# A change to a kernel

A Trainium2 kernel in raw Bass. Each change is traced through the code before it is run; then its result is given, and at the end why.

## The inputs

The reference program's inputs, by name, type and shape:

~~~text
x: float32 [16, 256, 256]
itok_B_0_6: int32 [16]
L0_cond_down_w: float32 [8, 256, 128]
L0_cond_down_b: float32 [8, 128]
L0_cond_up_w: float32 [8, 128, 256]
L0_cond_up_b: float32 [8, 256]
L0_cond_ln_g: float32 [8, 256]
L0_cond_ln_b: float32 [8, 256]
L0_ffn_gate_w: float32 [256, 8]
L0_ffn_gate_b: float32 [8]
L0_ffn_sh_w1: float32 [256, 1024]
L0_ffn_sh_b1: float32 [1024]
L0_ffn_sh_w2: float32 [1024, 256]
L0_ffn_sh_b2: float32 [256]
L0_ffn_ew1: float32 [8, 256, 1024]
L0_ffn_eb1: float32 [8, 1024]
L0_ffn_ew2: float32 [8, 1024, 256]
L0_ffn_eb2: float32 [8, 256]
~~~

## The kernel

This version passes the check below. Parts that the changes do not touch are left out, as marked.

~~~python
import itertools
from contextlib import ExitStack
import concourse.bass as bass
from concourse import mybir
F32 = mybir.dt.float32
F16 = mybir.dt.float16
BF16 = mybir.dt.bfloat16
I32 = mybir.dt.int32
U32 = mybir.dt.uint32
ALU = mybir.AluOpType
ACT = mybir.ActivationFunctionType
AX = mybir.AxisListType
B, S, D = 16, 256, 256
NE, I = 8, 1024
P = 128
NP = B // 2
TS = 256
NF = 2 * B * S // TS
NX = NF - 1 + NE
HS = TS // 2
CAP = B * S + TS
ROWS = NE * CAP + TS
RH = 2 * D + 8
EXPMASK = 0x7F800000
TINY = 1e-30
NOWHERE = 1 << 20
NM = NE + 4
FIRST = -7
NS = 4 * NP
def base(p):
    return 7 * p // 2 + FIRST
def at(s, o):
    return [p for p in range(NP) if s - base(p) == o]
def then(s, o):
    return [p for p in range(NP) if s - base(p) == o + (p < NP - 2)]
UNITS = [(NE, 0), (NE, 1)] + [(r, m) for r in range(NE) for m in range(2)]
NU = len(UNITS)
EARLY = 4
PT = 2
PACE = 6
MIX = NF + 1 - (NX - NF)
TILE = list(range(MIX)) + [k for j in range(NX - NF) for k in ((NF + j, MIX + j) if j < NX - NF - 1 else (NF + j,))]
READ = MIX - (NX - MIX) - 1
DONE = 23
def blocks(n):
    return 2 if TILE[n] < NF else 1
def cell(k, n):
    return slice(k * NX + TILE[n], k * NX + TILE[n] + 1)
def upto(n):
    return sum(blocks(k) for k in range(n))
def seen(p, hi):
    return p + 1 + (p > 0 or hi == 4)
def turns(p):
    return 16 * 4 * len(range(p % 3 + (3 if p % 3 < PT else 0), p + 1, 3))
def late(n, c, d):
    return [u for u in range(EARLY, NU) if 4 * n + c - PACE * (u - EARLY) == d]
def adaln_moe(nc, x, xt, ids, wpack, vecs, gnb, gate_w, gate_b, w1, w2, b1, b2, out):
    ctx = ExitStack()
    with ctx:
        def sb(name, shape, dt):
            return ctx.enter_context(nc.sbuf_tensor(name, shape, dt))
        def sem(name):
            return ctx.enter_context(nc.semaphore(name))
        xs_d = nc.dram_tensor("xs_rows", (ROWS, RH // 2), I32, kind="Internal").ap()
        wreg = sb("wreg", [P, NE * 4096], F32)
        hf = sb("hf", [P, 4, 512], F32)
        hh = sb("hh", [P, 2, 4096], F16)
        hl = sb("hl", [P, 2, 4096], F16)
        stage = sb("stage", [P, 2, 2048], F32)
        xT16 = sb("xT16", [P, 3, 2048], F16)
        b2w = sb("b2w", [P, 2, 2, D], F32)
        b2t = sb("b2t", [P, 3, D], F32)
        b2s = sb("b2s", [P, D], F32)
        prm = sb("prm", [P, NE + 1, 16], F32)
        prmr = sb("prmr", [P, NE, 16], F32)
        prme = sb("prme", [P, 3, 16], F32)
        ident = sb("ident", [P, P], F32)
        b1t = sb("b1t", [P, NE + 1, 8], F32)
        mxa = sb("mxa", [P, NM], F32)
        sm = sb("sm", [P, 20], F32)
        xgm = sb("xgm", [P, 6, 2, 4], F32)
        wsel = sb("wsel", [P, 4, 3, 2], F32)
        etab = sb("etab", [1, 5 * NX + 2 * NE], I32)
        we = wreg[:, :].bitcast(F16)
        weu = we.rearrange("p (e m h n) -> p e m h n", e=NE, m=2, h=2)
        wsh = weu[:, NE - 1, :, :, :]
        def carve(first, end, *sizes):
            ends = list(itertools.accumulate(sizes, initial=first))
            assert ends[-1] <= end, (ends[-1], end)
            return [wreg[:, a:a + n] for a, n in zip(ends, sizes)]
        SLOT = [4096 * i for i in range(NE + 1)]
# ... lines 92 to 107 left out
        gw = gw_.rearrange("p (k e) -> p k e", k=2)
        gwh = gwh_.bitcast(F16).rearrange("p (k n) -> p k n", k=2)
        idt = idt_[0:1, :].bitcast(I32)
        ups = ups_.rearrange("p (s d) -> p s d", s=3)
        gbs = gbs_.rearrange("p (s q d) -> p s q d", s=4, q=2)
        yb = yb_.rearrange("p (r b n) -> p r b n", r=2, b=2)
        ones, tri = ones_.bitcast(F16), tri_.bitcast(F16)
        Mp = Mp_.bitcast(F16).rearrange("p (r k e) -> p r k e", r=2, e=NE)
        base16 = base_.bitcast(F16)[0:1, 0:32].rearrange("p (i e) -> p i e", e=NE)
        Lg, MX, EX = (a.rearrange("p (r i e) -> p r i e", r=2, e=NE) for a in (Lg_, MX_, EX_))
        ix8 = ix_.bitcast(U32).rearrange("p (r i e) -> p r i e", r=2, e=NE)
        MQ = MQ_.rearrange("p (r i q e) -> p r i q e", r=2, q=2, e=NE)
        PQ = PQ_.rearrange("p (i q e) -> p i q e", q=2, e=NE)
        pos = pos_.bitcast(I32).rearrange("p (r i q) -> p r i q", r=3, q=2)
        rw = rw_.rearrange("p (k i) -> p k i", i=4)
        xr = xr_.bitcast(F16).rearrange("p (r i n) -> p r i n", r=3, n=RH)
        acc = acc_.rearrange("p (r i d) -> p r i d", r=6, d=D)
        zpad = zpad_.bitcast(F16).rearrange("p (j n) -> p j n", j=2)
        ltri = ltri_[0:1, :].rearrange("p (a b) -> p a b", b=NE)
        lw, eq = (a[0:1, :].rearrange("p (a b) -> p a b", b=NE) for a in (lw_, eq_))
        t3 = t3_[0:1, :].rearrange("p (k n) -> p k n", n=NX)
        ge = ge_[0:1, :].rearrange("p (a b) -> p a b", b=32)
        tg = tg_[0:1, :].rearrange("p (a b) -> p a b", b=NE)
        H = [ctx.enter_context(nc.psum_tensor(f"H{i}", [P, 512], F32)) for i in range(4)]
        Y = [ctx.enter_context(nc.psum_tensor(f"Y{i}", [P, 512], F32)) for i in range(2)]
        U = ctx.enter_context(nc.psum_tensor("U", [P, 512], F32))
        Z = ctx.enter_context(nc.psum_tensor("Z", [P, 512], F32))
        XS, XI, XM = sm[:, 0:1], sm[:, 1:2], sm[:, 2:3]
        HI_, TMP, WI, HB = sm[:, 3:4], sm[:, 4:5], sm[:, 5:6], sm[:, 6:7]
        XN, GM, TMP2 = sm[:, 7:8], sm[:, 8:9], sm[:, 9:10]
        small_max = sm[0:NM, 10:11]
        GS, GI, LS = sm[:, 11:12], sm[:, 14:15], sm[:, 15:16]
        M = H[3]
        LG = M[:, 0:64].rearrange("p (i n) -> p i n", i=4)
        RANK = M[:, 64:96].rearrange("p (i e) -> p i e", e=NE)
        COUNT = U[:, 0:NE]
        MX0 = H[2]
        def z_of(b):
            return (H[0] if b == 1 else Z)[:, 0:256]
        def u_of(b):
            return {1: H[1], 3: H[2]}.get(b, U)
        def tn_of(b):
            return Y[b % 2][:, :].rearrange("p (k t) -> p k t", k=2)
        def cols_of(b):
            return slice(b % 2 * 256, b % 2 * 256 + 256)
        def bound(u):
            return {0: M, 1: Y[1], 3: Z}.get(u, U)[:, 0:P]
        def part(u):
            return sm[:, 16 + u % 2:17 + u % 2]
        def leading(ap):
            return ap.bitcast(BF16)[:, 1::2]
        def scale_of(u):
            return sm[:, 12 + u % 2:13 + u % 2]
        def unit_dst(u):
            rank, m = UNITS[u]
            return wsh[:, m, :, :] if rank == NE else weu[:, rank, m, :, :]
        def xT16_of(p):
            return xT16[:, p % 3, :].rearrange("p (a t) -> p a t", a=4)
        def xTe_of(n):
            return xT16[:, (0, 0, 2)[n % 3], (n % 3 == 1) * 1024:(n % 3 == 1) * 1024 + 1024].rearrange("p (a t) -> p a t", a=4)
        b2f = xT16[:, 1, 0:1024].bitcast(F32).rearrange("p (j d) -> p j d", j=2)
        hhw = hh[:, 1, 2048:3072].bitcast(F32).rearrange("p (j d) -> p j d", j=2)
        hlw = hl[:, 1, 2048:3072].bitcast(F32).rearrange("p (j d) -> p j d", j=2)
        def yo_of(n):
            return (hhw, hlw)[n % 2]
        def acc_of(b):
            return acc[:, b // 2 % 6, 2 * (b % 2):2 * (b % 2) + 2, :]
        def yb_of(b):
            return yb[:, b // 2 % 2, b % 2, :]
        def bc(ap, shape):
            return ap.broadcast_to(shape)
        d_small, d_ids, d_sc, d_add, d_pad = (sem("d_" + n) for n in ("small", "ids", "sc", "add", "pad"))
        d_b2s = sem("d_b2s")
        d_x = [sem(f"d_x{i}") for i in range(12)]
        d_xT, d_wp, d_up = ([sem(f"d_{n}{i}") for i in range(3)] for n in ("xT", "wp", "up"))
        d_gb = [sem(f"d_gb{i}") for i in range(4)]
        d_tr = [sem(f"d_tr{i}") for i in range(3)]
        d_row = [sem(f"d_row{i}") for i in range(3)]
        d_out = [sem(f"d_out{i}") for i in range(6)]
        d_st = [sem(f"d_st{i}") for i in range(2)]
        d_xe, d_b2 = ([sem(f"d_{n}{i}") for i in range(3)] for n in ("xe", "b2"))
        d_me = [sem(f"d_me{i}") for i in range(6)]
        a_prm = sem("a_prm")
        p_tn, a_xt, v_xt = sem("p_tn"), sem("a_xt"), sem("v_xt")
        p_mxr, p_mxb, p_sum, p_cnt = (sem("p_" + n) for n in ("mxr", "mxb", "sum", "cnt"))
        p_z, p_up, p_lg, p_rank, p_h, p_y = (sem("p_" + n) for n in ("z", "up", "lg", "rank", "h", "y"))
        pe_h, pe_y = sem("pe_h"), sem("pe_y")
        a_z, a_n, a_xh, a_ex, a_g, a_hh, a_sum, a_high = (sem("a_" + n) for n in ("z", "n", "xh", "ex", "g", "hh", "sum", "high"))
        ae_g, ae_prm, ae_b2 = sem("ae_g"), sem("ae_prm"), sem("ae_b2")
        v_own = sem("v_own")
        v_mxs, v_mxd, v_xs, v_gate, v_const, v_zpad = (sem("v_" + n) for n in ("mxs", "mxd", "xs", "gate", "const", "zpad"))
        v_y, v_rs, v_t, v_xl, v_L, v_M, v_sc, v_pos, v_meta = (sem("v_" + n) for n in ("y", "rs", "t", "xl", "L", "M", "sc", "pos", "meta"))
        v_lo, v_acc, v_scale, v_low, v_ptab, v_etab, v_ord, v_tot = (sem("v_" + n) for n in ("lo", "acc", "scale", "low", "ptab", "etab", "ord", "tot"))
        ve_lo, v_yo, v_sel = (sem("v_" + n) for n in ("elo", "yo", "sel"))
        q_set, q_ident, q_tri, q_iota = (sem("q_" + n) for n in ("set", "ident", "tri", "iota"))
        q_xb, q_xn, q_acc, q_tok, q_b2 = (sem("q_" + n) for n in ("xb", "xn", "acc", "tok", "b2"))
        q_root, v_var = sem("q_root"), sem("v_var")
        out_rows = out.rearrange("b s d -> (b s) d")
        def scattered(eng):
            for i in range(3):
                eng.wait_ge(d_row[i], 16 * 8 * len(range(i, NP, 3)))
        def stored(eng):
            for i in range(6):
                eng.wait_ge(d_out[i], 32 * len(range(i, NP, 6)))
        def stage_source(w, m, u):
            dst = stage[:, u % 2, :]
            if m == 0:
                return w.rearrange("a (k p) n -> p (a k) n", p=P), dst.rearrange("p (k n) -> p k n", k=2)
            return w.rearrange("a (k p) n -> p (a k) n", p=P), dst.rearrange("p (k n) -> p k n", k=8)
        def sync_program(sp):
            def load_x(b):
                if b >= 12:
                    sp.wait_ge(d_out[b // 2 % 6], 32)
                sp.dma_start(acc_of(b), x[b].rearrange("(j p) d -> p j d", p=P)).then_inc(d_x[b % 12], 16)
            def load_xT(b):
                if b >= 3:
                    sp.wait_ge(p_z, b - 2)
                sp.dma_start(xT[:, b % 3, :], xt[b].rearrange("p k n -> p (k n)")).then_inc(d_xT[b % 3], 16)
            def load_adapter(b):
                if b >= 3:
                    sp.wait_ge(p_up, b - 2)
                    sp.wait_ge(q_xb, b - 2)
                r = sp.value_load(idt[0:1, b:b + 1], min_val=0, max_val=NE - 1)
                sp.dma_start(wpk[:, b % 3, :], wpack[bass.ds(r, 1), :, :].rearrange("a p n -> p (a n)")).then_inc(d_wp[b % 3], 16)
                sp.dma_start(ups[:, b % 3, :], vecs[bass.ds(r, 1), 0:D].broadcast_to([P, D])).then_inc(d_up[b % 3], 16)
            def load_gb(b):
                if b >= 4:
                    sp.wait_ge(q_xn, b - 3)
                r = sp.value_load(idt[0:1, b:b + 1], min_val=0, max_val=NE - 1)
                sp.dma_start(gbs[:, b % 4, :, :].rearrange("p q d -> p (q d)"), vecs[bass.ds(r, 1), D:3 * D].broadcast_to([P, 2 * D])).then_inc(d_gb[b % 4], 16)
            def turn_rows(p):
                sp.wait_ge(v_xl, p + 1)
                if p >= 3:
                    sp.wait_ge(p_h, 8 * (p - 2))
                    sp.wait_ge(p_lg, p - 2)
                for i in range(4):
                    sp.dma_start_transpose(xT16_of(p)[:, :, i * P:(i + 1) * P], xr[:, p % 3, i, 0:2 * D]).then_inc(d_tr[p % 3], 16)
            def load_stage(u):
                rank, m = UNITS[u]
                if u == 2:
                    sp.wait_ge(v_ord, 1)
                sp.wait_ge(v_low, u - 1)
                e = sp.value_load(etab[0:1, 5 * NX + NE + rank:5 * NX + NE + rank + 1], min_val=0, max_val=NE - 1)
                src, dst = stage_source((w1, w2)[m][bass.ds(e, 1), :, :], m, u)
                sp.dma_start(dst, src).then_inc(d_st[u % 2], 16)
            def store_out(b):
                sp.wait_ge(v_acc, b + 1)
                sp.dma_start(out[b].rearrange("(j p) d -> p j d", p=P), acc_of(b)).then_inc(d_out[b // 2 % 6], 16)
            def pad(e):
                r = sp.value_load(etab[0:1, 5 * NX + e:5 * NX + e + 1], min_val=0, max_val=ROWS - TS)
                sp.dma_start(xs_d[bass.ds(r, TS), :].rearrange("(j p) n -> p j n", p=P), zpad[:, :, :].bitcast(I32)).then_inc(d_pad, 16)
            def load_rows(n):
# ... lines 260 to 262 left out
                if n < 3:
                    sp.wait_ge(p_h, 8 * (NP - 1))
                    sp.wait_ge(p_lg, NP - 1)
                else:
                    sp.wait_ge(pe_h, 4 * (n - 2))
                nr = blocks(n) * P
                r = sp.value_load(etab[0:1, cell(1, n)], min_val=0, max_val=ROWS - TS)
                sp.dma_start_transpose(xTe_of(n)[:, :, 0:nr], xs_d[bass.ds(r, nr), 0:D].bitcast(F16)).then_inc(d_xe[n % 3], 16)
                if n >= 6:
                    sp.wait_ge(d_add, 16 * upto(n - 5))
                sp.dma_start(xgm[:, n % 6, 0:blocks(n), :], xs_d[bass.ds(r, nr), D:RH // 2].bitcast(F32).rearrange("(j p) d -> p j d", p=P)).then_inc(d_me[n % 6], 16)
                if n >= 3:
                    sp.wait_ge(q_b2, upto(n - 2) + n - 2)
                e = sp.value_load(etab[0:1, cell(0, n)], min_val=0, max_val=NE - 1)
                sp.dma_start(b2t[:, n % 3, :], b2[bass.ds(e, 1), :].broadcast_to([P, D])).then_inc(d_b2[n % 3], 16)
# ... lines 278 to 301 left out
            for s in range(NS):
# ... lines 303 to 318 left out
                for p in at(s, 6):
                    if p >= PT:
                        turn_rows(p)
                if s >= 6 and s % 2 == 0:
                    store_out((s - 6) // 2)
                if s == 0:
# ... lines 325 to 335 left out
            for n in range(NX + 1):
                if n + 2 < NX:
                    load_rows(n + 2)
                for c in range(4):
                    for u in late(n, c, -8):
                        load_stage(u)
            sp.wait_ge(d_add, 16 * upto(NX))
        def gpsimd_program(pool):
            pool.memset(ident[:, :], 0.0).then_inc(q_set, 1)
# ... lines 345 to 364 left out
            def root(p, lo=0, hi=4):
                pool.wait_ge(v_var, seen(p, hi))
                pool.tensor_tensor(rs[:, p % 2, 1, lo:hi], rs[:, p % 2, 0, lo:hi], half[:, lo:hi], ALU.pow).then_inc(q_root, 1)
            def rows(b):
                pool.wait_ge(v_t, b + 1)
                y = yb_of(b).rearrange("p (j d) -> p j d", j=2)
                pool.tensor_tensor(y, y, bc(gbs[:, b % 4, 1:2, :], [P, 2, D]), ALU.add).then_inc(q_xn, 1)
            def residual(b):
                pool.wait_ge(q_xn, b + 1)
                pool.tensor_tensor(acc_of(b), acc_of(b), yb_of(b).rearrange("p (j d) -> p j d", j=2), ALU.add).then_inc(q_acc, 1)
            def tokens(p):
                if p >= 3:
                    pool.wait_ge(d_row[p % 3], 16 * 8 * (p // 3))
                pool.iota(xr[:, p % 3, :, 2 * D + 6:RH].bitcast(I32), pattern=[[P, 4], [0, 1]], base=512 * p, channel_multiplier=1).then_inc(q_tok, 1)
            def scatter(p, i):
                pool.wait_ge(v_pos, p + 1)
                pool.wait_ge(v_meta, p + 1)
                pool.wait_ge(v_xl, p + 1)
                pool.wait_ge(q_tok, p + 1)
                for q in range(2):
                    pool.indirect_dma_start(xs_d, bass.IndirectOffsetOnAxis(pos[:, p % 3, i, q:q + 1], 0), xr[:, p % 3, i, :].bitcast(I32), None).then_inc(d_row[p % 3], 16)
            xb(0)
            xb(1)
            root(0, 0, 2)
            root(0, 2, 4)
            rows(0)
            rows(1)
            xb(2)
            xb(3)
            root(1)
            residual(0)
            residual(1)
            tokens(0)
            for s in range(NS):
                for p in at(s, 3):
                    root(p)
                for p in at(s, 5):
                    rows(2 * p)
                    rows(2 * p + 1)
                for p in at(s, 0):
                    xb(2 * p)
                for p in at(s, 1):
                    xb(2 * p + 1)
                for p in at(s, 6):
                    residual(2 * p)
                    residual(2 * p + 1)
                    tokens(p)
                for p in range(NP):
                    for i in range(4):
                        if s == base(p) + (11 + i if p < NP - 2 else 10 + i // 2):
                            scatter(p, i)
            def weigh_bias(n):
                pool.wait_ge(v_sel, n + 1)
                pool.wait_ge(d_b2[n % 3], 16 * (n // 3 + 1))
                if n >= 2:
                    pool.wait_ge(v_yo, n - 1)
                for j in range(blocks(n)):
                    pool.tensor_scalar(b2w[:, n % 2, j, :], b2t[:, n % 3, :], wsel[:, n % 4, 0, j:j + 1], None, ALU.mult).then_inc(q_b2, 1)
                pool.wait_ge(q_b2, upto(n + 1) + n)
                pool.wait_ge(ae_b2, upto(n + 1))
                w = b2w[:, n % 2, 0:blocks(n), :]
                pool.tensor_tensor(w, w, b2f[:, 0:blocks(n), :], ALU.add).then_inc(q_b2, 1)
            def add_rows(n):
                pool.wait_ge(v_yo, n + 1)
                if n:
                    pool.wait_ge(d_add, 16 * upto(n))
                for j in range(blocks(n)):
                    pool.indirect_dma_start(out_rows, bass.IndirectOffsetOnAxis(xgm[:, n % 6, j, 3:4].bitcast(I32), 0), yo_of(n)[:, j, :],
                                            None, bounds_check=B * S - 1, oob_is_err=False, compute_op=ALU.add).then_inc(d_add, 16)
            weigh_bias(0)
            stored(pool)
            for n in range(1, NX):
                weigh_bias(n)
                add_rows(n - 1)
            add_rows(NX - 1)
        def scalar_program(act):
            def load_shared(m):
                src, dst = stage_source((w1, w2)[m][NE:NE + 1, :, :], m, m)
                act.dma_start(dst, src).then_inc(d_st[m], 16)
            load_shared(0)
            for dst, src in ((gnb_t[:, :], gnb.rearrange("t e (a c) -> (t e a) c", c=32)),
                             (b1t[:, :, :], b1),
                             (gw[:, :, :], gate_w.rearrange("(k p) e -> p k e", p=P)),
                             (gb[:, :], gate_b.rearrange("(a e) -> a e", a=1).broadcast_to([P, NE]))):
                act.dma_start(dst, src, allow_slow_non_contiguous=True).then_inc(d_small, 16)
            for b in range(2):
                act.dma_start(acc_of(b), x[b].rearrange("(j p) d -> p j d", p=P)).then_inc(d_x[b], 16)
            def relu(b):
                act.wait_ge(p_z, b + 1)
                if b >= 2:
                    act.wait_ge(p_up, b - 1)
                act.activation(zT[:, b % 2, :], z_of(b), ACT.Relu, bias=wpk[:, b % 3, 512:513]).then_inc(a_z, 1)
            def norm(p, lo=0, hi=4):
                act.wait_ge(v_rs, seen(p, hi))
                r = rs[:, p % 2, :, :]
                for i in range(lo, hi):
                    y = yb[:, p % 2, i // 2, i % 2 * D:(i % 2 + 1) * D]
                    act.activation(y, y, ACT.Identity, bias=r[:, 5, i:i + 1], scale=r[:, 4, i:i + 1]).then_inc(a_n, 1)
            def high_turned(b):
                act.wait_ge(p_tn, b + 1)
                act.wait_ge(v_xs, 1)
                act.activation(xT16_of(b // 2)[:, 0:2, cols_of(b)], tn_of(b), ACT.Copy, scale=XS).then_inc(a_xt, 1)
            def high_rows(p):
                act.wait_ge(q_xn, 2 * p + 2)
                act.wait_ge(v_xs, 1)
                if p >= 3:
                    act.wait_ge(d_row[p % 3], 16 * 8 * (p // 3))
                if p >= 3 + PT:
                    act.wait_ge(d_tr[p % 3], turns(p - 3))
                act.activation(xr[:, p % 3, :, 0:D], yb[:, p % 2, :, :].rearrange("p b (j d) -> p (b j) d", j=2), ACT.Copy, scale=XS).then_inc(a_xh, 1)
            def exps(p):
                act.wait_ge(v_sc, p + 1)
                act.activation(EX[:, p % 2, :, :], EX[:, p % 2, :, :], ACT.Exp).then_inc(a_ex, 1)
            def unit_out_free(u):
                rank, m = UNITS[u]
                if m == 0 and rank == 2:
                    act.wait_ge(v_xl, NP)
                    act.wait_ge(q_acc, B)
# ... lines 483 to 485 left out
                    scattered(act)
                if m == 0 and rank == 4:
                    stored(act)
                if m == 0 and rank == NE - 1:
                    act.wait_ge(p_y, B)
            def unit_sums(u):
# ... lines 492 to 498 left out
                rank, m = UNITS[u]
                if m == 0 and rank < NE:
                    e = act.value_load(etab[0:1, 5 * NX + NE + rank:5 * NX + NE + rank + 1], min_val=0, max_val=NE - 1)
                    act.activation(prmr[:, rank, :], prm[:, bass.ds(e, 1), :].rearrange("p a n -> p (a n)"), ACT.Copy).then_inc(a_prm, 1)
            def unit_high(u):
                act.wait_ge(a_sum, u + 1)
                act.wait_ge(v_scale, u + 1)
                act.activation(unit_dst(u)[:, 0, :], stage[:, u % 2, :], ACT.Copy, scale=scale_of(u)).then_inc(a_high, 1)
            def gelu(t, c):
                g = 8 * t + c
                pr = prm[:, NE, :]
                act.wait_ge(p_h, g + 1)
                act.wait_ge(v_scale, 1)
                if g >= 4:
                    act.wait_ge(v_lo, (g - 4) // 2 + 1)
                act.activation(hf[:, g % 4, :], H[g % 3][:, :], ACT.Gelu_apprx_tanh, bias=pr[:, c:c + 1], scale=pr[:, 8:9]).then_inc(a_g, 1)
            def high_h(t, q):
                pr = prm[:, NE, :]
                g = 8 * t + 2 * q
                act.wait_ge(a_g, g + 2)
                if t >= 2:
                    act.wait_ge(p_y, 2 * (t - 1))
                act.activation(hh[:, t % 2, q * 1024:(q + 1) * 1024], hf[:, g % 4:g % 4 + 2, :].rearrange("p a n -> p (a n)"), ACT.Copy, scale=pr[:, 9:10]).then_inc(a_hh, 1)
            unit_sums(0)
            relu(0)
            relu(1)
            load_shared(1)
            unit_high(0)
            relu(2)
            norm(0, 0, 2)
            norm(0, 2, 4)
            high_turned(0)
            high_turned(1)
            relu(3)
            high_rows(0)
            unit_sums(1)
            for s in range(NS):
                t, q = s // 4, s % 4
                gelu(t, 2 * q)
                gelu(t, 2 * q + 1)
                high_h(t, q)
                if s == 2:
                    high_turned(2)
                    high_turned(3)
                for p in at(s, 0):
                    relu(2 * p)
                for p in at(s, 1):
                    relu(2 * p + 1)
                for p in at(s, 5):
                    high_rows(p)
                for p in then(s, 8):
                    exps(p)
                for p in at(s, 4):
                    norm(p)
                if s == 1:
                    unit_high(1)
                if s == 28:
                    unit_high(2)
                if s == 29:
                    unit_high(3)
                if s == 27:
                    unit_sums(2)
                    unit_sums(3)
            def gelu_tile(n, c):
                pr = prme[:, n % 3, :]
                if c == 0:
                    if n >= 3:
                        act.wait_ge(v_yo, n - 2)
                    r = act.value_load(etab[0:1, cell(4, n)], min_val=0, max_val=NE - 1)
                    act.activation(pr[:, 0:12], prmr[:, bass.ds(r, 1), 0:12].rearrange("p a n -> p (a n)"), ACT.Copy).then_inc(ae_prm, 1)
                    act.wait_ge(ae_prm, n + 1)
                act.wait_ge(pe_h, 4 * n + c + 1)
                if n:
                    act.wait_ge(ve_lo, 4 * (n - 1) + c + 1)
                else:
                    act.wait_ge(v_lo, 4 * NP)
                w = blocks(n) * P
                for half in range(2):
                    ch = 2 * c + half
                    act.activation(hf[:, c, half * w:(half + 1) * w], H[c][:, half * w:(half + 1) * w],
                                   ACT.Gelu_apprx_tanh, bias=pr[:, ch:ch + 1], scale=pr[:, 8:9]).then_inc(ae_g, 1)
            def first_bias(n):
                act.wait_ge(v_sel, n + 1)
                if n:
                    act.wait_ge(q_b2, upto(n) + n)
                else:
                    act.wait_ge(d_b2s, 16)
                for j in range(blocks(n)):
                    act.activation(b2f[:, j, :], b2s[:, :], ACT.Copy, scale=wsel[:, n % 4, 2, j:j + 1]).then_inc(ae_b2, 1)
            for n in range(NX):
                for c in range(4):
                    gelu_tile(n, c)
                    if c == 2:
                        first_bias(n)
                    for u in late(n, c, 5):
                        unit_high(u)
                    for u in late(n, c, 0):
                        unit_sums(u)
        def vector_program(dve):
            own = itertools.count(1)
            def pow2(src, inverse, scale, tmp=TMP):
                dve.tensor_scalar(tmp.bitcast(I32), src.bitcast(I32), EXPMASK, None, ALU.bitwise_and).then_inc(v_own, 1)
                dve.wait_ge(v_own, next(own))
                dve.tensor_scalar(inverse, tmp, TINY, 2.0 ** -14, ALU.max, ALU.mult).then_inc(v_own, 1)
                dve.wait_ge(v_own, next(own))
                return dve.reciprocal(scale, inverse)
            def constants():
                dve.tensor_scalar(base16[:, :, :], bc(k_iota[0:1, 0:NE].unsqueeze(1), [1, 4, NE]), float(CAP), None, ALU.mult).then_inc(v_own, 1)
                next(own)
                dve.tensor_scalar(e_iota[0:1, :], k_iota[0:1, 0:NE + 1], float(CAP), None, ALU.mult).then_inc(v_own, 1)
                next(own)
                dve.tensor_scalar(j_iota[0:1, :], k_iota[0:1, 0:32], float(HS), None, ALU.mult).then_inc(v_own, 1)
                next(own)
                dve.tensor_scalar(r_kt[0:1, 0:NF], k_iota[0:1, 0:NF], float(TS), None, ALU.mult).then_inc(v_own, 1)
                next(own)
                dve.tensor_scalar(r_kt[0:1, NF:NX], k_iota[0:1, 0:NX - NF], float(HS), None, ALU.mult).then_inc(v_own, 1)
                dve.wait_ge(v_own, next(own))
                dve.tensor_tensor(ltri, bc(k_iota[0:1, 0:NE].unsqueeze(2), [1, NE, NE]), bc(k_iota[0:1, 0:NE].unsqueeze(1), [1, NE, NE]),
# ... lines 617 to 658 left out
            def gate_halves():
                pow2(mxa[:, NE + 3:NE + 4], GI, GS, TMP2).then_inc(v_own, 1)
                dve.wait_ge(v_own, next(own))
                dve.tensor_scalar(LS, GI, XI, None, ALU.mult).then_inc(v_own, 1)
                next(own)
                dve.tensor_scalar(gwh[:, :, 0:NE], gw[:, :, :], GS, None, ALU.mult).then_inc(v_own, 1)
                dve.wait_ge(v_own, next(own))
                dve.scalar_tensor_tensor(gwh[:, :, NE:2 * NE], gw[:, :, :], GS, gwh[:, :, 0:NE], ALU.mult, ALU.subtract).then_inc(v_gate, 1)
            def unit_scale(u):
                rank, m = UNITS[u]
                pr = prm[:, NE, :] if rank == NE else prmr[:, rank, :]
                dve.wait_ge(p_sum, u + 1)
                if rank < NE:
# ... lines 672 to 676 left out
                if m == 0:
# ... lines 678 to 681 left out
                    pow2(HB, HI_, pr[:, 9:10], TMP2).then_inc(v_scale, 1)
                else:
                    dve.tensor_scalar(pr[:, 10:11], WI, HI_, None, ALU.mult).then_inc(v_scale, 1)
                dve.wait_ge(v_scale, u + 1)
            def unit_low(u):
                dve.wait_ge(a_high, u + 1)
                dve.scalar_tensor_tensor(unit_dst(u)[:, 1, :], stage[:, u % 2, :], scale_of(u), unit_dst(u)[:, 0, :],
                                         ALU.mult, ALU.subtract).then_inc(v_low, 1)
# ... lines 690 to 703 left out
            def variances(p, n, lo=0, hi=4):
                dve.wait_ge(v_own, n)
                dve.tensor_scalar(rs[:, p % 2, 0, lo:hi], mv[:, p % 2, lo:hi, 1], 1e-5, None, ALU.add).then_inc(v_var, 1)
            def roots(p, lo=0, hi=4):
                m, r = mv[:, p % 2, lo:hi, :], rs[:, p % 2, :, lo:hi]
                dve.wait_ge(q_root, seen(p, hi))
                dve.scalar_tensor_tensor(r[:, 2, :], r[:, 1, :], -0.5, r[:, 0, :], ALU.mult, ALU.mult).then_inc(v_own, 1)
                dve.wait_ge(v_own, next(own))
                dve.tensor_tensor(r[:, 3, :], r[:, 2, :], r[:, 1, :], ALU.mult).then_inc(v_own, 1)
                dve.wait_ge(v_own, next(own))
                dve.scalar_tensor_tensor(r[:, 4, :], r[:, 3, :], 1.5, r[:, 1, :], ALU.add, ALU.mult).then_inc(v_own, 1)
                dve.wait_ge(v_own, next(own))
                dve.scalar_tensor_tensor(r[:, 5, :], m[:, :, 0], -1.0, r[:, 4, :], ALU.mult, ALU.mult).then_inc(v_rs, 1)
            def low_turned(b):
                dve.wait_ge(a_xt, b + 1)
                xp = xT16_of(b // 2)
                dve.scalar_tensor_tensor(xp[:, 2:4, cols_of(b)], tn_of(b), XS, xp[:, 0:2, cols_of(b)], ALU.mult, ALU.subtract).then_inc(v_xt, 1)
            def gain(b):
                dve.wait_ge(a_n, 2 * b + 2)
                dve.wait_ge(d_gb[b % 4], 16 * (b // 4 + 1))
                y = yb_of(b).rearrange("p (j d) -> p j d", j=2)
                dve.tensor_tensor(y, y, bc(gbs[:, b % 4, 0:1, :], [P, 2, D]), ALU.mult).then_inc(v_t, 1)
            def low_rows(p):
                dve.wait_ge(a_xh, p + 1)
                dve.scalar_tensor_tensor(xr[:, p % 3, :, D:2 * D], yb[:, p % 2, :, :].rearrange("p b (j d) -> p (b j) d", j=2), XS,
                                         xr[:, p % 3, :, 0:D], ALU.mult, ALU.subtract).then_inc(v_xl, 1)
            def choose(p):
                r = p % 2
                L = Lg[:, r, :, :]
# ... lines 733 to 757 left out
            def place(p):
                r = p % 2
                dve.wait_ge(p_rank, p + 1)
                dve.tensor_tensor(PQ, MQ[:, r, :, :, :], bc(RANK.unsqueeze(2), [P, 4, 2, NE]), ALU.mult).then_inc(v_own, 1)
                dve.wait_ge(v_own, next(own))
                if p >= 3:
                    dve.wait_ge(d_row[p % 3], 16 * 8 * (p // 3))
                with nc.allow_low_precision("positions"):
                    dve.reduce_sum(pos[:, p % 3, :, :], PQ, AX.X).then_inc(v_pos, 1)
# ... lines 767 to 793 left out
            iot = k_iota[0:1, 0:NE]
            sq, sf, sh, sn = [1, NE, NE], [1, NF, NE], [1, NX - NF, NE], [1, NX, NE]
            def order():
                dve.wait_ge(p_cnt, 1)
# ... lines 798 to 821 left out
            def running(dst, src):
                dve.tensor_tensor(lw, ltri, bc(src.unsqueeze(1), sq), ALU.mult).then_inc(v_own, 1)
                dve.wait_ge(v_own, next(own))
                dve.reduce_sum(dst, lw, AX.X).then_inc(v_own, 1)
                dve.wait_ge(v_own, next(own))
            def tile_counts():
# ... lines 828 to 851 left out
                running(cm, od)
                dve.tensor_scalar(cm, cm, tot, float(NF), ALU.add, ALU.is_le).then_inc(v_own, 1)
                dve.wait_ge(v_own, next(own))
                dve.tensor_tensor(od, od, cm, ALU.mult).then_inc(v_own, 1)
# ... lines 856 to 858 left out
                running(cm, fz)
                dve.tensor_scalar(cf[:, 1:NE + 1], cm, float(NF), None, ALU.min).then_inc(v_own, 1)
                next(own)
                dve.scalar_tensor_tensor(dl, fz, -float(TS), bd, ALU.mult, ALU.add).then_inc(v_own, 1)
                dve.wait_ge(v_own, next(own))
            def tables():
                dve.tensor_tensor(tg[:, 0:NF, :], bc(k_iota[0:1, 0:NF].unsqueeze(2), sf), bc(cf[:, 1:NE + 1].unsqueeze(1), sf), ALU.is_ge).then_inc(v_own, 1)
                next(own)
                dve.tensor_tensor(fz, cf[:, 1:NE + 1], cf[:, 0:NE], ALU.subtract).then_inc(v_own, 1)
# ... lines 868 to 878 left out
                next(own)
                dve.tensor_tensor(tg[:, NF:NX, :], bc(k_iota[0:1, 0:NX - NF].unsqueeze(2), sh), bc(cm.unsqueeze(1), sh), ALU.is_ge).then_inc(v_own, 1)
                dve.wait_ge(v_own, next(own))
                dve.reduce_sum(t3[:, 0, :], tg, AX.X).then_inc(v_own, 1)
                dve.wait_ge(v_own, next(own))
                dve.tensor_tensor(tg[:, 0:NF, :], tg[:, 0:NF, :], bc(dl.unsqueeze(1), sf), ALU.mult).then_inc(v_own, 1)
                next(own)
                dve.tensor_tensor(tg[:, NF:NX, :], tg[:, NF:NX, :], bc(dg.unsqueeze(1), sh), ALU.mult).then_inc(v_own, 1)
                next(own)
                dve.tensor_scalar(etab[0:1, 4 * NX:5 * NX], t3[:, 0, :], float(NE - 1), None, ALU.min).then_inc(v_own, 1)
# ... lines 889 to 896 left out
                dve.wait_ge(v_own, next(own))
                dve.tensor_scalar(t3[:, 1, 0:NF], t3[:, 1, 0:NF], bs[:, 0:1], float(NE * CAP), ALU.add, ALU.min).then_inc(v_own, 1)
                next(own)
                dve.tensor_scalar(t3[:, 1, NF:NX], t3[:, 1, NF:NX], rz[:, 0:1], float(NE * CAP), ALU.add, ALU.min).then_inc(v_own, 1)
                next(own)
                dve.tensor_scalar(etab[0:1, 3 * NX:4 * NX], t3[:, 0, :], 4.0, None, ALU.add).then_inc(v_own, 1)
# ... lines 903 to 910 left out
            def low_h(t, q):
                pr = prm[:, NE, :]
                g = 8 * t + 2 * q
                dve.wait_ge(a_hh, 4 * t + q + 1)
                if t >= 2:
                    dve.wait_ge(p_y, 2 * (t - 1))
                dve.scalar_tensor_tensor(hl[:, t % 2, q * 1024:(q + 1) * 1024], hf[:, g % 4:g % 4 + 2, :].rearrange("p a n -> p (a n)"), pr[:, 9:10],
                                         hh[:, t % 2, q * 1024:(q + 1) * 1024], ALU.mult, ALU.subtract).then_inc(v_lo, 1)
            def shared_rows(b):
                pr = prm[:, NE, :]
                dve.wait_ge(p_y, b + 1)
                dve.wait_ge(q_acc, b + 1)
                a = acc_of(b).rearrange("p j d -> p (j d)")
                dve.scalar_tensor_tensor(a, Y[b % 2][:, :], pr[:, 10:11], a, ALU.mult, ALU.add).then_inc(v_acc, 1)
# ... lines 925 to 937 left out
            for s in range(NS):
                t, q = s // 4, s % 4
                for p in at(s, 2):
                    statistics(2 * p)
                for p in at(s, 3):
                    variances(p, statistics(2 * p + 1))
                if s == 26:
                    order()
                if s >= 6 and s % 2 == 0:
                    shared_rows((s - 6) // 2)
                for p in at(s, 6):
                    low_rows(p)
                for p in at(s, 4):
                    roots(p)
                for p in at(s, 5):
                    gain(2 * p)
                    gain(2 * p + 1)
                for p in then(s, 10):
                    place(p)
                    weigh(p)
                for p in then(s, 8):
                    choose(p)
                if s == 1:
                    unit_scale(1)
                if s == 28:
                    unit_scale(2)
                low_h(t, q)
                if s == 0:
                    gate_halves()
                if s == 2:
                    low_turned(2)
                    low_turned(3)
                    unit_low(1)
                if s == 27:
                    tile_counts()
                if s == 28:
                    unit_scale(3)
                    tables()
                    unit_low(2)
                if s == 29:
                    unit_low(3)
            def split_h(n, c):
                pr = prme[:, n % 3, :]
                w = blocks(n) * TS
                dst = slice(c * w, (c + 1) * w)
                if n >= 2:
                    dve.wait_ge(pe_y, n - 1)
                else:
                    dve.wait_ge(p_y, B - 2 + 2 * n)
                dve.wait_ge(ae_g, 8 * n + 2 * c + 2)
                dve.tensor_scalar(hh[:, n % 2, dst], hf[:, c, 0:w], pr[:, 9:10], None, ALU.mult).then_inc(v_own, 1)
                dve.wait_ge(v_own, next(own))
                dve.scalar_tensor_tensor(hl[:, n % 2, dst], hf[:, c, 0:w], pr[:, 9:10], hh[:, n % 2, dst],
                                         ALU.mult, ALU.subtract).then_inc(ve_lo, 1)
            def select(n):
                nb = blocks(n)
                pr, w, m = prme[:, n % 3, :], wsel[:, n % 4, :, 0:nb], xgm[:, n % 6, 0:nb, :]
                dve.wait_ge(d_me[n % 6], 16 * (n // 6 + 1))
                dve.wait_ge(ae_prm, n + 1)
                if n >= 4:
                    dve.wait_ge(q_b2, upto(n - 3) + n - 3)
                    dve.wait_ge(v_yo, n - 3)
                dve.tensor_scalar(w[:, 2, :], m[:, :, 2], pr[:, 11:12], None, ALU.is_equal).then_inc(v_own, 1)
                next(own)
                dve.scalar_tensor_tensor(w[:, 0, :], m[:, :, 2], pr[:, 11:12], m[:, :, 0], ALU.is_equal, ALU.mult).then_inc(v_own, 1)
                dve.wait_ge(v_own, next(own))
                dve.tensor_tensor(w[:, 0, :], w[:, 0, :], m[:, :, 1], ALU.add).then_inc(v_sel, 1)
                dve.wait_ge(v_sel, n + 1)
                dve.tensor_scalar(w[:, 1, :], w[:, 0, :], pr[:, 10:11], None, ALU.mult).then_inc(v_own, 1)
                dve.wait_ge(v_own, next(own))
            def evacuate(n):
                dve.wait_ge(pe_y, n + 1)
                dve.wait_ge(q_b2, upto(n + 1) + n + 1)
                if n >= 2:
                    dve.wait_ge(d_add, 16 * upto(n - 1))
                for j in range(blocks(n)):
                    t = dve.scalar_tensor_tensor(yo_of(n)[:, j, :], Y[n % 2][:, j * D:(j + 1) * D], wsel[:, n % 4, 1, j:j + 1],
                                                 b2w[:, n % 2, j, :], ALU.mult, ALU.add)
                t.then_inc(v_yo, 1)
            for n in range(NX + 1):
                if n < NX:
                    select(n)
                    for c in range(4):
                        split_h(n, c)
                        for u in late(n, c, 6):
                            unit_low(u)
                        for u in late(n, c, 4):
                            unit_scale(u)
                        if n == 0 and c == 0:
                            shared_rows(B - 3)
                        if n == 0 and c == 3:
                            shared_rows(B - 2)
                            shared_rows(B - 1)
                if n >= 1:
                    evacuate(n - 1)
        def tensor_program(pe):
            def unit_bound(u):
                pe.wait_ge(a_sum, u + 1)
                if u == 1:
                    pe.wait_ge(v_xt, 2)
                elif u == 3:
                    pe.wait_ge(a_z, B)
                elif u:
                    pe.wait_ge(v_scale, u)
                if u == 2:
                    pe.wait_ge(v_ord, 1)
                if u == 0:
                    pe.wait_ge(q_ident, 1)
                pe.matmul(bound(u), leading(part(u)).broadcast_to([P, P]), leading(ident[:, :]), start=True, stop=True).then_inc(p_sum, 1)
            def down(b):
                pe.wait_ge(d_wp[b % 3], 16 * (b // 3 + 1))
                pe.wait_ge(d_xT[b % 3], 16 * (b // 3 + 1))
                if b:
                    pe.wait_ge(a_z, b)
                for k in range(2):
                    t = pe.matmul(z_of(b), wpk[:, b % 3, k * P:(k + 1) * P], xT[:, b % 3, k * 256:(k + 1) * 256],
                                  start=k == 0, stop=k == 1)
                t.then_inc(p_z, 1)
            def up(b):
                pe.wait_ge(a_z, b + 1)
                if b == 3:
                    pe.wait_ge(v_xs, 1)
                elif b >= 2:
                    pe.wait_ge(v_y, b)
                for j in range(2):
                    t = pe.matmul(u_of(b)[:, j * D:(j + 1) * D], zT[:, b % 2, j * P:(j + 1) * P], wpk[:, b % 3, 256:512], start=True, stop=True)
                t.then_inc(p_up, 1)
# ... lines 1065 to 1074 left out
            def logits(p):
                if p < PT:
                    pe.wait_ge(v_xt, 2 * p + 2)
                else:
                    pe.wait_ge(d_tr[p % 3], turns(p))
                pe.wait_ge(v_gate, 1)
# ... lines 1081 to 1102 left out
            def total():
                pe.wait_ge(v_tot, NP)
                pe.wait_ge(v_y, B)
                pe.matmul(COUNT, ones[:, :], Mp[:, NP % 2, 7, :], start=True, stop=True).then_inc(p_cnt, 1)
            def gemm1(t, c):
                g = 8 * t + c
                if c == 0 and t < PT:
                    pe.wait_ge(v_xt, 2 * t + 2)
                elif c == 0:
# ... lines 1112 to 1123 left out
            def gemm2(t, j):
                pe.wait_ge(v_lo, 4 * t + 4)
                b = 2 * t + j // 2
                if j % 2 == 0 and b >= 2:
                    pe.wait_ge(v_acc, b - 1)
                if t == 0 and j == 0:
                    pe.wait_ge(v_low, 2)
                    pe.wait_ge(v_xt, 3)
                if t == 0 and j == 2:
                    pe.wait_ge(v_xt, 4)
                for c in range(8):
                    for n, (hx, h) in enumerate(((hh, 0), (hh, 1), (hl, 0))):
                        m = pe.matmul(Y[b % 2][:, j % 2 * D:(j % 2 + 1) * D], hx[:, t % 2, c * 512 + j * P:c * 512 + (j + 1) * P],
                                      wsh[:, 1, h, c * D:(c + 1) * D], start=c == 0 and n == 0, stop=c == 7 and n == 2)
                if j % 2:
                    m.then_inc(p_y, 1)
            def warm(n):
                for i in range(n):
                    pe.matmul(H[0][:, :], zpad[:, 0, 0:P], zpad[:, 0, 0:512], start=True, stop=True)
            def read_slot(n):
                return pe.value_load(etab[0:1, cell(2, n)], min_val=0, max_val=8192 * (NE - 1))
# ... lines 1145 to 1174 left out
                    rank(p)
                for p in then(s, 7):
                    logits(p)
                if s == 2:
                    turn(2)
                    turn(3)
                for p in at(s, 1):
                    up(2 * p)
                    down(2 * p + 1)
                for p in at(s, 2):
                    up(2 * p + 1)
                for p in at(s, 0):
                    down(2 * p)
                if s == 0:
                    unit_bound(1)
                if s == 28:
                    unit_bound(3)
                if s == 25:
                    total()
                if s == 30:
                    pe.wait_ge(v_etab, 1)
                    ready = pe.value_load(etab[0:1, 3 * NX:3 * NX + 1], min_val=4, max_val=2 * NE + 2)
                    slots = {0: read_slot(0)}
            def expert_gemm1(n, e):
                pe.wait_ge(d_xe[n % 3], 16 * (n // 3 + 1))
                xp = xTe_of(n)
                for c in range(4):
                    if n:
                        pe.wait_ge(ae_g, 8 * (n - 1) + 2 * c + 2)
                    else:
                        pe.wait_ge(a_g, 8 * NP)
                    w = blocks(n) * P
                    for half in range(2):
                        col = (2 * c + half) * P
                        for i, (k, h, a) in enumerate((k, h, a) for k in range(2) for h, a in ((0, 0), (0, 2), (1, 0))):
                            m = pe.matmul(H[c][:, half * w:(half + 1) * w], we[:, bass.ds(e + h * 2048 + k * 1024 + col, P)],
                                          xp[:, a + k, 0:w], start=i == 0, stop=i == 5)
                    m.then_inc(pe_h, 1)
                    if c == 1 and n + 1 < MIX:
                        slots[n + 1] = read_slot(n + 1)
                    for u in late(n, c, 4):
                        unit_bound(u)
            def expert_gemm2(n, e):
                pe.wait_ge(ve_lo, 4 * n + 4)
                if n >= 2:
                    pe.wait_ge(v_yo, n - 1)
                else:
                    pe.wait_ge(v_acc, B - 1 + n)
                w = blocks(n) * P
                k = n - READ + MIX
                for j in range(blocks(n)):
                    if j and MIX <= k < NX:
                        slots[k] = read_slot(k)
                    for c in range(8):
                        for i, (hx, h) in enumerate(((hh, 0), (hh, 1), (hl, 0))):
                            m = pe.matmul(Y[n % 2][:, j * D:(j + 1) * D], hx[:, n % 2, c * w + j * P:c * w + (j + 1) * P],
                                          we[:, bass.ds(e + 4096 + h * 2048 + c * D, D)], start=c == 0 and i == 0, stop=c == 7 and i == 2)
                m.then_inc(pe_y, 1)
            for n in range(NX + 1):
                if n < NX:
                    if n < DONE:
                        pe.wait_ge(v_low, ready)
                    elif n == DONE:
                        pe.wait_ge(v_low, NU)
                    expert_gemm1(n, slots[n])
                if n + 1 < DONE:
                    ready = pe.value_load(etab[0:1, cell(3, n + 1)], min_val=4, max_val=2 * NE + 2)
                if n == 0:
                    for j in range(4):
                        gemm2(NP - 1, j)
                else:
                    expert_gemm2(n - 1, slots[n - 1])
        block = ctx.enter_context(nc.Block())
        block.sync(sync_program)
        block.gpsimd(gpsimd_program)
        block.scalar(scalar_program)
        block.vector(vector_program)
        block.tensor(tensor_program)
def kernel(**inputs):
    import numpy as np
    import concourse.bacc as bacc
    from concourse.bass_utils import run_bass_kernel_spmd
    g = {k: np.ascontiguousarray(v) for k, v in inputs.items()}
    wd, wu = g["L0_cond_down_w"], g["L0_cond_up_w"]
    lay = {
        "x": g["x"],
        "xt": g["x"].reshape(B, S, 2, P).transpose(0, 3, 2, 1),
        "ids": g["itok_B_0_6"],
        "wpack": np.concatenate([wd[:, 0:P, :], wd[:, P:2 * P, :], wu, g["L0_cond_down_b"][:, :, None]], axis=2),
        "vecs": np.concatenate([g["L0_cond_up_b"], g["L0_cond_ln_g"], g["L0_cond_ln_b"]], axis=1),
        "gnb": np.stack([g["L0_cond_ln_g"], g["L0_cond_ln_b"]]),
        "gate_w": g["L0_ffn_gate_w"],
        "gate_b": g["L0_ffn_gate_b"],
        "w1": np.concatenate([g["L0_ffn_ew1"], g["L0_ffn_sh_w1"][None]]),
        "w2": np.concatenate([g["L0_ffn_ew2"], g["L0_ffn_sh_w2"][None]]),
        "b1": np.concatenate([g["L0_ffn_eb1"], g["L0_ffn_sh_b1"][None]]).reshape(NE + 1, I // P, P).transpose(2, 0, 1),
        "b2": np.concatenate([g["L0_ffn_eb2"], g["L0_ffn_sh_b2"][None]]),
    }
    nc = bacc.Bacc("TRN2", target_bir_lowering=False, num_devices=1)
    arrays, args = {}, []
    for name, a in lay.items():
        arrays[f"in_{name}"] = np.ascontiguousarray(a)
        args.append(nc.dram_tensor(f"in_{name}", a.shape, mybir.dt.from_np(a.dtype), kind="ExternalInput").ap())
    args.append(nc.dram_tensor("out_y", (B, S, D), F32, kind="ExternalOutput").ap())
# ... lines 1279 to 1282 left out
~~~

## The check

Each version is built for the chip and then run in the instruction-level simulator with its race detector on. The run must end, and the outputs must be finite and agree with the reference within bounds. A version can fail by a data race, a semaphore race, a deadlock, NaN or inf, wrong values, a read of memory that it has not written, or a refusal by the build. The simulator fills memory that was never written with NaN and refuses most reads of bytes that still belong to an earlier tile.

## Change 1, to the kernel above

~~~diff
--- before.py
+++ after.py
@@ -38,8 +38,8 @@
 EARLY = 4
 PT = 2
 PACE = 6
-MIX = NF + 1 - (NX - NF)
-TILE = list(range(MIX)) + [k for j in range(NX - NF) for k in ((NF + j, MIX + j) if j < NX - NF - 1 else (NF + j,))]
+MIX = 2 * NF - NX
+TILE = list(range(MIX)) + [k for j in range(NX - NF) for k in (NF + j, MIX + j)]
 READ = MIX - (NX - MIX) - 1
 DONE = 23
 def blocks(n):
@@ -150,6 +150,8 @@
             return Y[b % 2][:, :].rearrange("p (k t) -> p k t", k=2)
         def cols_of(b):
             return slice(b % 2 * 256, b % 2 * 256 + 256)
+        def out_of(n, j):
+            return (U, Z)[n % 2][:, 0:D] if j and n >= DONE else Y[n % 2][:, j * D:(j + 1) * D]
         def bound(u):
             return {0: M, 1: Y[1], 3: Z}.get(u, U)[:, 0:P]
         def part(u):
@@ -417,7 +419,7 @@
                 pool.wait_ge(v_sel, n + 1)
                 pool.wait_ge(d_b2[n % 3], 16 * (n // 3 + 1))
                 if n >= 2:
-                    pool.wait_ge(v_yo, n - 1)
+                    pool.wait_ge(v_yo, upto(n - 1))
                 for j in range(blocks(n)):
                     pool.tensor_scalar(b2w[:, n % 2, j, :], b2t[:, n % 3, :], wsel[:, n % 4, 0, j:j + 1], None, ALU.mult).then_inc(q_b2, 1)
                 pool.wait_ge(q_b2, upto(n + 1) + n)
@@ -425,10 +427,10 @@
                 w = b2w[:, n % 2, 0:blocks(n), :]
                 pool.tensor_tensor(w, w, b2f[:, 0:blocks(n), :], ALU.add).then_inc(q_b2, 1)
             def add_rows(n):
-                pool.wait_ge(v_yo, n + 1)
-                if n:
-                    pool.wait_ge(d_add, 16 * upto(n))
                 for j in range(blocks(n)):
+                    pool.wait_ge(v_yo, upto(n) + j + 1)
+                    if n and j == 0:
+                        pool.wait_ge(d_add, 16 * upto(n))
                     pool.indirect_dma_start(out_rows, bass.IndirectOffsetOnAxis(xgm[:, n % 6, j, 3:4].bitcast(I32), 0), yo_of(n)[:, j, :],
                                             None, bounds_check=B * S - 1, oob_is_err=False, compute_op=ALU.add).then_inc(d_add, 16)
             weigh_bias(0)
@@ -563,7 +565,7 @@
                 pr = prme[:, n % 3, :]
                 if c == 0:
                     if n >= 3:
-                        act.wait_ge(v_yo, n - 2)
+                        act.wait_ge(v_yo, upto(n - 2))
                     r = act.value_load(etab[0:1, cell(4, n)], min_val=0, max_val=NE - 1)
                     act.activation(pr[:, 0:12], prmr[:, bass.ds(r, 1), 0:12].rearrange("p a n -> p (a n)"), ACT.Copy).then_inc(ae_prm, 1)
                     act.wait_ge(ae_prm, n + 1)
@@ -981,7 +983,7 @@
                 w = blocks(n) * TS
                 dst = slice(c * w, (c + 1) * w)
                 if n >= 2:
-                    dve.wait_ge(pe_y, n - 1)
+                    dve.wait_ge(pe_y, upto(n - 1))
                 else:
                     dve.wait_ge(p_y, B - 2 + 2 * n)
                 dve.wait_ge(ae_g, 8 * n + 2 * c + 2)
@@ -996,7 +998,7 @@
                 dve.wait_ge(ae_prm, n + 1)
                 if n >= 4:
                     dve.wait_ge(q_b2, upto(n - 3) + n - 3)
-                    dve.wait_ge(v_yo, n - 3)
+                    dve.wait_ge(v_yo, upto(n - 3))
                 dve.tensor_scalar(w[:, 2, :], m[:, :, 2], pr[:, 11:12], None, ALU.is_equal).then_inc(v_own, 1)
                 next(own)
                 dve.scalar_tensor_tensor(w[:, 0, :], m[:, :, 2], pr[:, 11:12], m[:, :, 0], ALU.is_equal, ALU.mult).then_inc(v_own, 1)
@@ -1006,14 +1008,13 @@
                 dve.tensor_scalar(w[:, 1, :], w[:, 0, :], pr[:, 10:11], None, ALU.mult).then_inc(v_own, 1)
                 dve.wait_ge(v_own, next(own))
             def evacuate(n):
-                dve.wait_ge(pe_y, n + 1)
                 dve.wait_ge(q_b2, upto(n + 1) + n + 1)
                 if n >= 2:
                     dve.wait_ge(d_add, 16 * upto(n - 1))
                 for j in range(blocks(n)):
-                    t = dve.scalar_tensor_tensor(yo_of(n)[:, j, :], Y[n % 2][:, j * D:(j + 1) * D], wsel[:, n % 4, 1, j:j + 1],
-                                                 b2w[:, n % 2, j, :], ALU.mult, ALU.add)
-                t.then_inc(v_yo, 1)
+                    dve.wait_ge(pe_y, upto(n) + j + 1 if n >= DONE else upto(n + 1))
+                    dve.scalar_tensor_tensor(yo_of(n)[:, j, :], out_of(n, j), wsel[:, n % 4, 1, j:j + 1],
+                                             b2w[:, n % 2, j, :], ALU.mult, ALU.add).then_inc(v_yo, 1)
             for n in range(NX + 1):
                 if n < NX:
                     select(n)
@@ -1217,7 +1218,7 @@
             def expert_gemm2(n, e):
                 pe.wait_ge(ve_lo, 4 * n + 4)
                 if n >= 2:
-                    pe.wait_ge(v_yo, n - 1)
+                    pe.wait_ge(v_yo, upto(n - 1))
                 else:
                     pe.wait_ge(v_acc, B - 1 + n)
                 w = blocks(n) * P
@@ -1227,9 +1228,9 @@
                         slots[k] = read_slot(k)
                     for c in range(8):
                         for i, (hx, h) in enumerate(((hh, 0), (hh, 1), (hl, 0))):
-                            m = pe.matmul(Y[n % 2][:, j * D:(j + 1) * D], hx[:, n % 2, c * w + j * P:c * w + (j + 1) * P],
+                            m = pe.matmul(out_of(n, j), hx[:, n % 2, c * w + j * P:c * w + (j + 1) * P],
                                           we[:, bass.ds(e + 4096 + h * 2048 + c * D, D)], start=c == 0 and i == 0, stop=c == 7 and i == 2)
-                m.then_inc(pe_y, 1)
+                    m.then_inc(pe_y, 1)
             for n in range(NX + 1):
                 if n < NX:
                     if n < DONE:
~~~

### Trace

1. Hunks in order.
- `MIX`, `TILE`, and so `READ`: tile order, `blocks`, `upto`, `cell`, slot reads.
- `out_of`: for `j` = 1 and n >= `DONE`, output in U or Z instead of Y.
- `weigh_bias`: threshold on `v_yo`.
- `add_rows`: `v_yo` waited per block; the `d_add` wait stays at j = 0.
- `gelu_tile`, `select`: `v_yo` thresholds. `split_h`: `pe_y` threshold.
- `evacuate`: `pe_y` wait per block, source `out_of`, one `v_yo` increment per block.
- `expert_gemm2`: `v_yo` threshold, destination `out_of`, `pe_y` increment per block.

2. Constants. NF = 2*16*256/256 = 32 and NX = 39. Before, MIX = 33 - 7 = 26. After, MIX = 64 - 39 = 25. The new `TILE` is 0..24, then (32,25), (33,26), ..., (38,31): 25 + 14 = 39 entries, each of 0..38 once. Thus n = 25, 27, ..., 37 are half tiles (one block) and n = 26, 28, ..., 38 are full. `upto(39)` = 64 + 7 = 71, so the final wait `16 * upto(NX)` matches the number of adds. Positions n < 25 keep their tiles, so `ready` from `cell(3, n + 1)` for n + 1 < 23 is unchanged.

3. Does every `slots[n]` exist before use? `slots[0]` is read at s == 30. `if c == 1 and n + 1 < MIX` fills 1..24 during gemm1 of 0..23. READ = 25 - 14 - 1 = 10, so in `expert_gemm2` k = n + 15, and `MIX <= k < NX` holds for n = 10..23, giving k = 25..38. The read needs j = 1, and n = 10..23 are all full tiles. `slots[25]` arrives in loop 11 and `slots[38]` in loop 24, well before use. No KeyError and no stale slot.

4. Are too many register values live? At loop 24 in gemm2(23), slots 23..38 are live: 16. Before, the peak was 24..38 in loop 25: 15. `ready` is last used at n = 22. The growth is one value; the Trainium skill gives no register count, so this stays a small unproved item and not a finding.

5. Are U and Z free at n >= 23? Writers of U are `u_of`, COUNT and `bound(u)`. The last `unit_bound(17)` sits at 4n + c - 78 = 4, so n = 20, c = 2. Its reader, `unit_scale(17)`, precedes `v_scale` = 18; `unit_high(17)` waits `v_scale`, `unit_low(17)` waits `a_high`, then `v_low` reaches 18. PE runs `pe.wait_ge(v_low, NU)` at n == DONE, before gemm1(23) and so before gemm2(23). NU = 2 + 16 = 18. Z was last used by `z_of` and `bound(3)`: `a_z` = B was awaited before bound(3), and unit 3's scale precedes `v_low` 18. `unit_low(17)` is at 4n + c = 84, n = 21, so DVE reaches it without needing gemm1(23). Both banks are closed by that wait.

6. Reuse of U and Z inside the tail. n = 23 uses Z for j = 1; n = 24, 26, ..., 38 use U; odd n from 25 have no j = 1. For gemm2(26), `v_yo >= upto(25)` = 50 means all blocks of tiles 0..24 are evacuated, including U of tile 24. Y[0] is covered by the same wait. For gemm2(25), `upto(24)` = 48 covers Y[1] and Z of tile 23.

7. Can DVE read a bank while PE writes it? The PSUM page of the Trainium skill makes same bank and quadrant a collision even at disjoint columns. For n < 23, `evacuate` waits `upto(n + 1)`, both blocks complete, since both share Y. First trip n = 0: waits 2. n = 22: waits 46. For n = 23, j = 0 waits 47 and reads Y[1][0:256] while PE may write Z; j = 1 waits 48 and reads Z. The following gemm2(24) writes Y[0] and U. n = 25: waits 51, one block in Y[1], then gemm2(26) is in Y[0]/U. Last, n = 38: `upto(38)` = 69, waits 70 then 71. No shared bank in flight.

8. Does the `pe_y` count fit its increments? `m.then_inc(pe_y, 1)` is inside the j loop, after the eight c, so one per block. The TensorE page says matmuls complete in program order, so count `upto(n)+1` does mean block 0. `split_h(n)` waits `upto(n - 1)`: tiles 0..n-2 fully read, so `hh`/`hl[:, n % 2]` are free. n = 2 waits 2; n = 26 waits `upto(25)` = 50; n = 38 waits `upto(37)` = 68. Each equals the old tile condition.

9. Remaining `v_yo` waits.
- `weigh_bias(n)` needs b2w[n%2] of tile n-2: `upto(n - 1)`.
- `gelu_tile(n)` needs prme[n%3] of tile n-3: `upto(n - 2)`.
- `select(n)` needs wsel[n%4] of tile n-4: `upto(n - 3)`, with the `q_b2` wait beside it.
All printed users are converted. Lines 260 to 262 of `load_rows` are left out; nothing is guessed there.

10. `add_rows` per block. Block j waits `upto(n)+j+1`, exactly the increment after DVE wrote `yo_of(n)[:, j, :]`. DMA of block 0 reads columns DVE does not touch in block 1. Does the accumulate ordering survive? `if n and j == 0` waits `16 * upto(n)` before the first DMA of tile n, and that precedes j = 1 too. The count is exact because no later add is in flight. `evacuate(n)` waits `16 * upto(n - 1)`, so tile n-2's adds have left the same yo buffer. Two blocks of one tile were unordered before and still are; the removed order between them was none.

11. Does yo alias something being read? `hhw` and `hlw` lie in slot 1, columns 2048:3072. Tile h data uses 4 * 512 = 2048 columns at most. gemm2(7, j) of the shared expert does read there, but evacuate(0) waits `pe_y` 2, issued after it on the in-order PE. Disjoint or ordered.

12. Deadlock? `split_h(n)` needs gemm2(n-2), in PE loop n-1, which needs ve_lo 4(n-1) from DVE loop n-2 and v_yo `upto(n - 3)` from evacuate(n-4). gemm2(n-1) in PE loop n needs split_h(n-1) and evacuate(n-3), both earlier than DVE loop n's evacuate. Pool's add_rows(n-1) follows weigh_bias(n), which needs select(n) and v_yo `upto(n - 1)`, both reached before evacuate(n). No cycle, tail included: evacuate(38) needs only gemm2(38) and weigh_bias(38).

13. Operands: U and Z are F32 [P, 512], slice [:, 0:256] is one bank; `scalar_tensor_tensor` still has one PSUM tensor input. `start` at c == 0, i == 0 per block clears U or Z before accumulation, so old bits do not matter.

14. Forecast: no fault found. The riskiest access is gemm2(23) writing Z and gemm2(24) writing U, closed by `pe.wait_ge(v_low, NU)` and, on reuse, `pe.wait_ge(v_yo, upto(n - 1))`. What remains is the extra live slot value and the unprinted lines. The version should pass.

Verdict before the run: it passes the check (chance of passing: 88 in 100).

### Result

The version passed the check. It also gave the right result on a Trainium2 chip.

## Why change 1 passed

A near version failed with a data race:

~~~text
PsumBankConflict: PSUM bank conflict (core 0): DVE READ(Y0) and the earlier PE WRITE(Y0) both use PSUM bank 4, partitions 0-31, and nothing orders them: the earlier instruction is PE instruction #1580 and engine DVE is only synchronized with PE instructions through #1556.
Prior Instruction I-11046 :  PE Matmult out=[dt.float32@Y0_set+256:[[512, 128], [1, 256]]] in=[dt.float16@wreg_set:R[PE_tmp_11012][[65536, 128], [1, 256]], dt.float16@hl_set+1920:[[8192, 128], [1, 128]]] start_tensor_calc=False stop_tensor_calc=True tile_size=(128, 128) tile_position=(0, 0)  update:S[pe_y]++1
[cut]
~~~

From that version to this one:

~~~diff
--- before.py
+++ after.py
@@ -151,4 +151,6 @@
         def cols_of(b):
             return slice(b % 2 * 256, b % 2 * 256 + 256)
+        def out_of(n, j):
+            return (U, Z)[n % 2][:, 0:D] if j and n >= DONE else Y[n % 2][:, j * D:(j + 1) * D]
         def bound(u):
             return {0: M, 1: Y[1], 3: Z}.get(u, U)[:, 0:P]
@@ -1011,6 +1013,6 @@
                     dve.wait_ge(d_add, 16 * upto(n - 1))
                 for j in range(blocks(n)):
-                    dve.wait_ge(pe_y, upto(n) + j + 1)
-                    dve.scalar_tensor_tensor(yo_of(n)[:, j, :], Y[n % 2][:, j * D:(j + 1) * D], wsel[:, n % 4, 1, j:j + 1],
+                    dve.wait_ge(pe_y, upto(n) + j + 1 if n >= DONE else upto(n + 1))
+                    dve.scalar_tensor_tensor(yo_of(n)[:, j, :], out_of(n, j), wsel[:, n % 4, 1, j:j + 1],
                                              b2w[:, n % 2, j, :], ALU.mult, ALU.add).then_inc(v_yo, 1)
             for n in range(NX + 1):
@@ -1227,5 +1229,5 @@
                     for c in range(8):
                         for i, (hx, h) in enumerate(((hh, 0), (hh, 1), (hl, 0))):
-                            m = pe.matmul(Y[n % 2][:, j * D:(j + 1) * D], hx[:, n % 2, c * w + j * P:c * w + (j + 1) * P],
+                            m = pe.matmul(out_of(n, j), hx[:, n % 2, c * w + j * P:c * w + (j + 1) * P],
                                           we[:, bass.ds(e + 4096 + h * 2048 + c * D, D)], start=c == 0 and i == 0, stop=c == 7 and i == 2)
                     m.then_inc(pe_y, 1)
~~~

The result holds because a block-level wait on `pe_y` is used only where the two blocks of a tile do not share a PSUM bank. The easiest place to break is `evacuate`. `pe_y` now rises once per block, so a wait for `upto(n) + j + 1` lets the DVE read block 0 while the PE still writes block 1.

For n < `DONE`, both blocks are halves of the one bank `Y[n % 2]`. `dve.wait_ge(pe_y, upto(n) + j + 1 if n >= DONE else upto(n + 1))` makes the DVE wait for both. From n = 23, `out_of` sends block 1 to Z or U. The DVE then reads Y while the PE writes the other bank.

The near version waited `upto(n) + j + 1` for every tile with both blocks in Y. Its message names that pair: a DVE read of Y0 against the PE write at `Y0_set+256`, the last matmul of block 1. The DVE was synchronized only through #1556. The write is #1580, 24 later, and 8 × 3 = 24 is one block of matmuls.

The PSUM page states the rule: two engines on one bank and quadrant collide even at disjoint columns. The message reports a breach of it. U and Z are free by then through `pe.wait_ge(v_low, NU)`, and their reuse is held by `pe.wait_ge(v_yo, upto(n - 1))`.

The trace in hindsight. Step 7 decided it: it put the whole-tile wait beside the shared Y bank and the block wait beside the split banks. Steps 5 and 6 closed the takeover and reuse of U and Z. The recount agrees: MIX 25, 71 blocks, waits 46 at n = 22, 47 and 48 at n = 23, 70 and 71 at n = 38, slots 25 to 38 read for n = 10 to 23. One sentence in step 12 is false: `evacuate(38)` does not need only gemm2(38) and `weigh_bias(38)`, because it also waits `d_add` for `16 * upto(37)`. That wait is harmless, since Pool issues `add_rows(36)`, the last add it counts, before `weigh_bias(38)`, so the conclusion of no cycle stands. The build and run settle step 4's doubt about a sixteenth live slot value, and the chip result was given separately. Step 9 set aside the left-out lines of `load_rows`, and step 5 did not trace the readers of `u_of` and COUNT, whose lines are partly left out; the pass found no fault there.

To carry over. When a completion count of matmul writes to PSUM is split from per tile to per block so that a reader on another engine can start earlier, check that the block being read and the block still being written lie in different PSUM banks or different quadrants. Check also that any borrowed bank's earlier users have finished.
